# A change to a kernel

A Trainium2 kernel in raw Bass. Each change is traced through the code before it is run; then its result is given, and at the end why.

## The inputs

From the reference program:

~~~python
kernel_name = 'mk_seq_postln_d1_jaxref_r4_b56138'
_drawn_inputs = setup_inputs
def setup_inputs(seed: int=0):
    np.random.seed(seed)
    _w = jnp.asarray
    def _L0_attn_setup():
        import jax, jax.numpy as jnp
        import numpy as np
        import math
        D_MODEL = 512
        NUM_HEADS = 16
        HEAD_DIM = D_MODEL // NUM_HEADS
        key = jax.random.key(seed)
        k_x, k_wqkv, k_bqkv, k_wo, k_bo = jax.random.split(key, 5)
        B, S = (2, 512)
        scale = 1.0 / math.sqrt(D_MODEL)
        return {'x': jax.random.normal(k_x, (B, S, D_MODEL), dtype=jnp.float32), 'w_qkv': jax.random.normal(k_wqkv, (3 * D_MODEL, D_MODEL), dtype=jnp.float32) * scale, 'b_qkv': jax.random.normal(k_bqkv, (3 * D_MODEL,), dtype=jnp.float32) * 0.01, 'w_out': jax.random.normal(k_wo, (D_MODEL, D_MODEL), dtype=jnp.float32) * scale, 'b_out': jax.random.normal(k_bo, (D_MODEL,), dtype=jnp.float32) * 0.01}
    _L0_attn_in = _L0_attn_setup()
    def _L0_ffn_setup():
        import jax, jax.numpy as jnp
        import numpy as np
        ZERO_POINT = 128.0
        def _dequant(wq, scale):
            return (wq.astype(jnp.float32) - ZERO_POINT) * scale[:, None]
        key = jax.random.key(seed)
        ks = jax.random.split(key, 7)
        H, I = (512, 2048)
        B, S = (2, 512)
        hidden_state = jax.random.normal(ks[0], (B, S, H), dtype=jnp.float32)
        gate_w = jax.random.randint(ks[1], (I, H), 0, 64, dtype=jnp.int32)
        up_w = jax.random.randint(ks[2], (I, H), 0, 64, dtype=jnp.int32)
        down_w = jax.random.randint(ks[3], (H, I), 0, 64, dtype=jnp.int32)
        gate_scale = jax.random.uniform(ks[4], (I,), dtype=jnp.float32) * 0.02
        up_scale = jax.random.uniform(ks[5], (I,), dtype=jnp.float32) * 0.02
        down_scale = jax.random.uniform(ks[6], (H,), dtype=jnp.float32) * 0.02
        return {'hidden_state': hidden_state, 'gate_w': gate_w, 'gate_scale': gate_scale, 'up_w': up_w, 'up_scale': up_scale, 'down_w': down_w, 'down_scale': down_scale}
    _L0_ffn_in = _L0_ffn_setup()
    _d = {'L0_attn_x': _L0_attn_in['x'], 'L0_attn_w_qkv': _L0_attn_in['w_qkv'], 'L0_attn_b_qkv': _L0_attn_in['b_qkv'], 'L0_attn_w_out': _L0_attn_in['w_out'], 'L0_attn_b_out': _L0_attn_in['b_out'], 'L0_ffn_gate_w': _L0_ffn_in['gate_w'], 'L0_ffn_gate_scale': _L0_ffn_in['gate_scale'], 'L0_ffn_up_w': _L0_ffn_in['up_w'], 'L0_ffn_up_scale': _L0_ffn_in['up_scale'], 'L0_ffn_down_w': _L0_ffn_in['down_w'], 'L0_ffn_down_scale': _L0_ffn_in['down_scale']}
    _x0 = _d['L0_attn_x']
    _d['L0_attn_x'] = jax.random.normal(jax.random.fold_in(jax.random.key(seed), 1), (4, 512, 512), dtype=_x0.dtype)
    del _x0
    return _d
def setup_inputs(seed=0):
    import zlib
    import numpy as np
    out = dict(_drawn_inputs(seed))
    spreads = {}
    factors = {}
    for name, (base, spread) in spreads.items():
        noise = np.random.default_rng([zlib.crc32(name.encode()), seed]).standard_normal(out[name].shape)
        drawn = base * np.exp(spread * noise) if base else spread * noise
        out[name] = jnp.asarray(drawn.astype(out[name].dtype))
    for name, factor in factors.items():
        out[name] = (out[name] * factor).astype(out[name].dtype)
    return out
~~~

## The kernel

This version passes the check below. Parts that the changes do not touch are left out, as marked.

~~~python
import concourse.bass as bass
from concourse import mybir
from contextlib import ExitStack
from itertools import chain
def postln_block_kernel(nc: bass.Bass, x, w_qkv, b_qkv, w_out, b_out, gate_w, gate_scale, up_w, up_scale,
                        down_w, down_scale, out):
    F32, F32R, I32, U32 = mybir.dt.float32, mybir.dt.float32r, mybir.dt.int32, mybir.dt.uint32
    BF16 = mybir.dt.bfloat16
    ALU, ACT = mybir.AluOpType, mybir.ActivationFunctionType
    P = 128
    B, S, D = x.shape
    HD = 32
    H = D // HD
    I = gate_w.shape[0]
    ND = D // P
    NT = S // P
    NI = I // P
    HG = P // HD
    NG = H // HG
    NE = 3 * D
    QH = NT // 2
    GROUPS = B * NG
    SCALE = float(HD) ** -0.5
    EPS = 1e-5
    ZERO_POINT = 128.0
    EXACT = 257
    FLOOR = -3.0e38
    TPR = 4
    STEPS = 16
    SCORE_STEPS = {0: (0, (2,)), 3: (0, (3,)), 8: (1, (0, 1))}
    PER_GROUP = len(SCORE_STEPS)
    MAX_STEPS = {0: (0, 2, (0, 1, 2, 3)), 3: (0, 3, (0, 1)), 4: (0, 3, (2, 3)),
                 8: (1, 0, (0, 1, 2, 3)), 9: (1, 1, (0, 1)), 10: (1, 1, (2, 3))}
    EXP_STEPS = {1: (0, 2, (0, 1)), 2: (0, 2, (2, 3)), 4: (0, 3, (0, 1)), 5: (0, 3, (2, 3)),
                 9: (1, 0, (0, 1)), 10: (1, 0, (2, 3)), 11: (1, 1, (0, 1)), 13: (1, 1, (2, 3))}
    def tasks_of(hf):
        pairs = [(hf, kb, heads, (QH * hf, QH * hf + 1)) for kb in range(QH * hf + 1) for heads in ((0, 1), (2, 3))]
        return pairs + [(hf, QH * hf + 1, tuple(range(HG)), (QH * hf + 1,))]
    TASKS = tasks_of(0) + tasks_of(1)
    BLOCKS = len(TASKS)
    TASK_STEPS = [0, 0, 2, 8, 8, 10, 10, 12, 12, 15]
    PRODUCTS = [(0, 1), (2,), (3, 4), (5, 6), (7, 8), (9,)]
    PRODUCT_STEPS = [8, 8, 12, 12, STEPS, STEPS]
    INVERSE_STEP = 15
    SLOTS = 6
    X_STEPS = [4, 4, 6, 6]
    W_TILES = [(kind, n) for n in range(2) for kind in "qk"] + [("v", t) for t in range(NT)] + [
        (kind, n) for n in range(2, NG) for kind in "qk"] + [("o", n) for n in range(ND)]
    NW = len(W_TILES)
    W_STEPS = {(0, 4): 8, (0, 7): 9, (1, 2): 12, (1, 4): 10, (1, 7): 11, (1, 9): 13, (1, 13): 14, (2, 2): 15}
    W_ORDER = list(range(8)) + [W_STEPS[at] for at in sorted(W_STEPS)]
    def w_tile(kind, n):
        return W_TILES.index((kind, n))
    def w_row(i):
        kind, n = W_TILES[i]
        return "qkvo".index(kind) * D + n * P
    MM = 3 * ND
    LAST = B - 1
    EVEN = [8, 0, 0, 4, 0, 4, 8, 0, 6, 0, 6, 0, 6, 0, 0, 6]
    def filling(G):
# ... lines 61 to 70 left out
        if g == 3:
            return ([("v", b + 1, 0), ("v", b + 1, 1)] + ahead, EVEN) if b < LAST else ([], [0] * STEPS)
        before = [("o", b - 1, t) for t in range(QH, NT)] if b > 0 else []
        jobs = before + ahead
        counts, skip = list(EVEN), 2 * MM - len(before) * MM
        for s in range(STEPS):
            taken = min(skip, counts[s])
            counts[s], skip = counts[s] - taken, skip - taken
            counts[s] = max(0, min(counts[s], MM * len(jobs) - sum(counts[:s])))
        return jobs, counts
    def tasks_at(s):
        return [i for i in range(BLOCKS) if TASK_STEPS[i] == s]
    def products_at(s):
        return [m for m in range(len(PRODUCTS)) if PRODUCT_STEPS[m] == s]
    def x_at(G, s):
        return [t for t in range(NT) if X_STEPS[t] == s] if G % NG == 2 else []
    FILLING = [filling(G) for G in range(GROUPS)]
    ENDED = {}
    for G, (jobs, counts) in enumerate(FILLING):
        for n, job in enumerate(jobs):
            step = next(s for s in range(STEPS) if sum(counts[:s + 1]) >= MM * (n + 1))
            ENDED.setdefault(G * STEPS + step + 1, []).append(job)
    WORK = 3
    PLACE = {}
    class Banks:
        def __init__(self):
            self.uses, self.ended, self.busy, self.now = [0] * WORK, list(range(-WORK, 0)), {}, 0
        def start(self, job):
            free = [i for i in range(WORK) if i not in self.busy.values()]
            i = min(free, key=lambda n: self.ended[n])
            PLACE[job] = (i, self.uses[i])
            self.uses[i] += 1
            self.busy[job] = i
        def end(self, job):
            self.now += 1
            self.ended[self.busy.pop(job)] = self.now
        def whole(self, *jobs):
            for job in jobs:
                self.start(job)
                self.end(job)
        def part(self, jobs, done, count):
            for n in range(done, done + count):
                if n % MM == 0:
                    self.start(jobs[n // MM])
                if n % MM == MM - 1:
                    self.end(jobs[n // MM])
# ... lines 117 to 119 left out
    for G, (jobs, counts) in enumerate(FILLING):
        for s in range(STEPS):
            for i in tasks_at(s):
                banks.whole(("t", G, i))
# ... lines 124 to 135 left out
    y1_dram = nc.dram_tensor("y1_scratch", (B * S, D), F32, kind="Internal").ap()
    gate_short = nc.dram_tensor("gate_short", (I, D), BF16, kind="Internal").ap()
    up_short = nc.dram_tensor("up_short", (I, D), BF16, kind="Internal").ap()
    down_short = nc.dram_tensor("down_short", (D, I), BF16, kind="Internal").ap()
    x_v = x.rearrange("b (t p) d -> b p t d", p=P)
    y1_v = y1_dram.rearrange("(b t p) d -> b p t d", p=P, t=NT)
    out_v = out.rearrange("b (t p) d -> b p t d", p=P)
    assert NI // TPR == B
    scan_v = [w.rearrange("(r t p) c -> r p t c", p=P, t=TPR) for w in (gate_w, up_w)] + [
        down_w.rearrange("(t p) (r c) -> r p t c", p=P, c=TPR * P)]
    gate_v = gate_w.rearrange("(i p) d -> i p d", p=P)
    up_v = up_w.rearrange("(i p) d -> i p d", p=P)
    down_v = down_w.rearrange("(t p) (r c) -> r t p c", p=P, c=TPR * P)
    FIRST_PIECES = [("g", 0), ("u", 0), ("g", 1), ("u", 1)] + [("d", 0, t) for t in range(ND)]
    def pieces_at(i):
        r, t = i // TPR + 1, i % TPR
        return ([("g", i + 2), ("u", i + 2)] if i + 2 < NI else []) + [("d", r, t) if r < NI // TPR else ("y", t)]
    PIECES = FIRST_PIECES + [p for i in range(NI) for p in pieces_at(i)]
    WEIGHTS = [p for p in PIECES if p[0] != "y"]
    INTS = 2
    HIDS = NT
    HELD = [NI - 1, NI - 5, NI - 6, NI - 10]
    MORE_FIRST, KEPT_FIRST = HELD[-1], NI - HIDS
    LEVEL_FRONT, LEVEL_INVERSE, LEVEL_PROBS = 40, 16, 24
    SHIFTS = 2
    CHUNKS = NI // TPR
    TURNS = list(range(9)) + [("y", 0)] + list(range(9, 12)) + [("y", 2)] + list(range(12, NI))
    LOADS = len(scan_v) * B
    PER_SCAN = 2
    SCAN_FIRST = 2
    SCAN_AT = [(SCAN_FIRST, 10), (SCAN_FIRST, 14)] + [(SCAN_FIRST + n, s) for n in range(1, LOADS) for s in (6, 14)]
    def of_batch(view, b):
        return view[bass.ds(b, 1)].rearrange("o p t d -> (o p) t d")
    ctx = ExitStack()
    with ctx:
        def sb(name, shape, dt=F32, where=ctx):
            return where.enter_context(nc.sbuf_tensor(name, shape, dt))
        def sem(name):
            return ctx.enter_context(nc.semaphore(name))
        ident = sb("ident", [P, P])
        x_tok = sb("x_tok", [P, NT, D])
        xT_hi = sb("xT_hi", [P, ND, S], F32R)
        xT_lo = sb("xT_lo", [P, ND, S], F32R)
        z_tok = sb("z_tok", [P, NT, D])
        scan_rows = sb("scan_rows", [P, 1])
        scan_top = sb("scan_top", [1, 1])
        wide_flag = sb("wide_flag", [1, 1], I32)
        ln_stat = sb("ln_stat", [P, NT, 6])
        ln_mv = sb("ln_mv", [P, NT, 2])
        ln_var = sb("ln_var", [P, NT])
        ln_rstd = sb("ln_rstd", [P, NT])
        half_power = sb("half_power", [P, NT])
        minus_zero = sb("minus_zero", [P, 1])
        sb("level_front", [P, LEVEL_FRONT])
        front = ExitStack()
        w_stage = sb("w_stage", [P, NW, D], F32, front)
        front.close()
        att = ExitStack()
        attT_hi, attT_lo, v_tok = [None] * 2, [None] * 2, [None] * 2
        attT_hi[1] = sb("attT_hi1", [P, NG, S], F32R, att)
        attT_lo[1] = sb("attT_lo1", [P, NG, S], F32R, att)
        v_tok[1] = sb("v_tok1", [P, NT, D], F32, att)
        scan_buf = sb("scan_buf", [P, NT, D], F32, att)
        attT_hi[0] = sb("attT_hi0", [P, NG, S], F32R, att)
        attT_lo[0] = sb("attT_lo0", [P, NG, S], F32R, att)
        v_tok[0] = sb("v_tok0", [P, NT, D], F32, att)
        q_sb = [sb(f"q_sb{i}", [P, S], F32, att) for i in range(2)]
        k_sb = [sb(f"k_sb{i}", [P, S], F32, att) for i in range(2)]
        wT_hi = sb("wT_hi", [P, ND, NE + D], F32R, att)
        wT_lo = sb("wT_lo", [P, ND, NE + D], F32R, att)
        causal = sb("causal", [P, S], F32, att)
        neg_max = sb("neg_max", [P, NT, HG], F32, att)
        row_sum = sb("row_sum", [P, NT, HG], F32, att)
        inv_sum = sb("inv_sum", [P, NT, HG], F32, att)
        sb("level_inverse", [P, LEVEL_INVERSE], F32, att)
        inv_wide = sb("inv_wide", [P, NT, HG, HD], F32, att)
        attT = sb("attT", [P, S], F32, att)
        scan_sums = sb("scan_sums", [P, LOADS * PER_SCAN], F32, att)
        minus_exact = sb("minus_exact", [P, 1], F32, att)
        bias_qk = sb("bias_qk", [P, 2 * NG], F32, att)
        bias_v = sb("bias_v", [P, D], F32, att)
        bias_o = sb("bias_o", [P, D], F32, att)
        sb("level_probs", [P, LEVEL_PROBS], F32, att)
        P_WIDTH = [(qb + 1) * P for qb in range(NT)]
        probs = [sb(f"probs{qb}", [P, HG, P_WIDTH[qb]], F32, att) for qb in range(NT)]
        probsT = sb("probsT", [P, SLOTS, HG * P], F32, att)
        att.close()
        ffn = ExitStack()
        hid_hi = sb("hid_hi", [P, HIDS, S], F32R, ffn)
        hid_lo = sb("hid_lo", [P, HIDS, S], F32R, ffn)
        third = ExitStack()
        stage_2 = sb("stage_2", [P, 3, ND, TPR * P], BF16, third)
        third.close()
        yT_next = sb("yT_next", [P, ND, S], F32, ffn)
        d_scaled = sb("d_scaled", [P, NT, D], F32, ffn)
        kept = ExitStack()
        hid_hi_more = sb("hid_hi_more", [P, KEPT_FIRST - MORE_FIRST, S], F32R, kept)
        hid_lo_more = sb("hid_lo_more", [P, KEPT_FIRST - MORE_FIRST, S], F32R, kept)
        kept.close()
        stage_0 = sb("stage_0", [P, 3, ND, TPR * P], BF16, ffn)
        stage_1 = sb("stage_1", [P, 3, ND, TPR * P], BF16, ffn)
        stage = [stage_0, stage_1, stage_2, stage_0]
        w_int = sb("w_int", [P, INTS, D], I32, ffn)
        d_scale = sb("d_scale", [P, D], F32, ffn)
        g_scale = sb("g_scale", [P, NI], F32, ffn)
        u_scale = sb("u_scale", [P, NI], F32, ffn)
        SPARE = D - 2 * NI
        sb("spare", [P, SPARE], F32, ffn)
        gateT = sb("gateT", [P, ND, I], F32R, ffn)
        upT = sb("upT", [P, ND, I], F32R, ffn)
        downT = sb("downT", [P, NI, D], F32R, ffn)
        silu = sb("silu", [P, 2, S], F32, ffn)
        hid = sb("hid", [P, 2, S], F32, ffn)
        w_shift = sb("w_shift", [P, SHIFTS, D], F32, ffn)
        ffn.close()
        raw = ExitStack()
        sb("ahead_of_weights", [P, 2 * HIDS * S + ND * S + (NT + INTS + 1) * D + 3 * ND * TPR * P + 2 * NI + SPARE], F32, raw)
        gateT_wide = sb("gateT_wide", [P, ND, I], F32, raw)
        upT_wide = sb("upT_wide", [P, ND, I], F32, raw)
        downT_wide = sb("downT_wide", [P, NI, D], F32, raw)
        raw.close()
        exact_weights, wide_weights = (gateT, upT, downT), (gateT_wide, upT_wide, downT_wide)
        bank = [ctx.enter_context(nc.psum_tensor(f"bank{i}", [P, 512], F32)) for i in range(8)]
        score, work, pv_acc = bank[0:HG], bank[HG:HG + WORK], bank[HG + WORK]
        gate_acc, up_acc, down_acc = bank[0:4:2], bank[1:4:2], bank[4:8]
        piece_bank = [gate_acc[1], up_acc[1]]
# ... lines 262 to 275 left out
        x_hi_done = sem("x_hi_done")
        score_full = [sem(f"score_full{j}") for j in range(HG)]
        max_done = sem("max_done")
        exp_done = sem("exp_done")
# ... lines 280 to 324 left out
        def wait_alone(eng, sem, value):
            value = eng.to_reg(value) if not isinstance(value, int) else value
            eng.wait_ge(consts_ready, 1)
            eng.wait_ge(sem, value)
        def turns_of(ahead):
            return TURNS if ahead else list(range(NI))
        def piece_place(piece, weights):
            gateT, upT, downT = weights
            kind, n = piece[:2]
            if kind == "g":
                return gateT[:, :, n * P:(n + 1) * P]
            if kind == "u":
                return upT[:, :, n * P:(n + 1) * P]
            if kind == "d":
                return downT[:, TPR * n:TPR * (n + 1), piece[2] * P:(piece[2] + 1) * P]
            return yT_next[:, n, :].rearrange("p (t q) -> p t q", t=NT)
        def hid_place(b, i):
            if isinstance(b, int) and b == LAST and MORE_FIRST <= i < KEPT_FIRST:
                return hid_hi_more[:, i - MORE_FIRST, :], hid_lo_more[:, i - MORE_FIRST, :]
            return hid_hi[:, i % HIDS, :], hid_lo[:, i % HIDS, :]
        def full_by(n, weights):
            return n + 1 if weights is wide_weights else sum(piece[0] == "y" for piece in PIECES[:n + 1])
        def piece_evicted(piece):
            if piece[0] == "y":
                return yT_kept, piece[1] + 1
            return fw_placed, WEIGHTS.index(piece) + 1
        def wait_full(eng, *job):
            i, n = PLACE[job]
            eng.wait_ge(work_full[i], n + 1)
        def wait_drained(eng, *job):
            i, n = PLACE[job]
            eng.wait_ge(work_drained[i], n + 1)
        def bank_of(*job):
            return work[PLACE[job][0]]
        def drained_of(*job):
            return work_drained[PLACE[job][0]]
        def evict_task(eng, G, i, copy):
            wait_full(eng, "t", G, i)
            copy(probsT[:, (G * BLOCKS + i) % SLOTS, :], bank_of("t", G, i)[:, :]).then_inc(drained_of("t", G, i), 1)
        def residual(b):
            return scan_buf if b == LAST else z_tok
# ... lines 366 to 368 left out
            def load_w(i):
                kind, n = W_TILES[i]
                src = w_out[n * P:(n + 1) * P, :] if kind == "o" else w_qkv[w_row(i):w_row(i) + P, :]
                sp.dma_start(w_stage[:, i, :], src).then_inc(w_loaded[i], 16)
            def load_x(t):
                sp.dma_start(x_tok[:, t, :], x_v[0][:, t, :]).then_inc(x_first[t], 16)
# ... lines 375 to 389 left out
            def load_x_ahead(b):
                for t in range(NT):
                    wait_full(sp, "x", b - 1, t)
                if b < B:
                    sp.dma_start(x_tok[:, :, :], x_v[b]).then_inc(x_loaded, 16)
                else:
                    sp.wait_ge(y1_stored, 16 * NT)
                    sp.dma_start(x_tok[:, :, :], y1_v[0]).then_inc(x_loaded, 16)
            load_x_ahead(1)
            def store_y1(b):
                for t in range(NT):
                    sp.wait_ge(y1_done, b * NT + t + 1)
                    sp.dma_start(y1_v[b][:, t, :], z_tok[:, t, :]).then_inc(y1_stored, 16)
            def load_scan(n):
                if n == 0:
                    wait_full(sp, "w", NW - 1)
                else:
                    sp.wait_ge(scanned, n * PER_SCAN)
                sp.dma_start(scan_buf[:, :, :].bitcast(I32),
                             scan_v[n % len(scan_v)][n // len(scan_v)]).then_inc(scan_loaded, 16)
            def load_short(r):
                sp.wait_ge(short_ready[r], 48)
                rows = slice(r * TPR * P, (r + 1) * TPR * P)
                for c in range(ND):
                    cols = slice(c * P, (c + 1) * P)
                    sp.dma_start(stage[r][:, 0, c, :], gate_short[rows, cols], transpose=True).then_inc(staged[0][r], 16)
                for c in range(ND):
                    cols = slice(c * P, (c + 1) * P)
                    sp.dma_start(stage[r][:, 1, c, :], up_short[rows, cols], transpose=True).then_inc(staged[1][r], 16)
                for t in range(TPR):
                    cols = slice((r * TPR + t) * P, (r * TPR + t + 1) * P)
                    sp.dma_start(stage[r][:, 2, t, :], down_short[:, cols], transpose=True).then_inc(staged[2][r], 16)
# ... lines 422 to 459 left out
            def store_out(b):
                for t in range(NT):
                    wait_alone(sp, out_done, b * NT + t + 1)
                    sp.dma_start(of_batch(out_v, b)[:, t, :], z_tok[:, t, :]).then_inc(out_stored, 16)
            def ffn_batch(b, ahead):
                if ahead:
                    wait_alone(sp, yT_kept, b * ND)
                    sp.dma_start(x_tok[:, :, :], of_batch(y1_v, b + 1)).then_inc(y_loaded, 16)
                store_out(b - 1)
                wait_alone(sp, out_stored, b * (16 * NT))
                sp.dma_start(z_tok[:, :, :], of_batch(y1_v, b)).then_inc(r_loaded, 16)
# ... lines 471 to 476 left out
        def _(pool):
# ... lines 478 to 487 left out
            def root(b, var, rstd):
                pool.wait_ge(var, b + 1)
                nc.gpsimd.tensor_tensor(ln_rstd[:, :], ln_var[:, :], half_power[:, :], ALU.pow).then_inc(rstd, 1)
            def apply_norm(b, t):
                if t == 0:
                    root(b, var_done, rstd_done)
                    wait_alone(pool, rstd_done, b + 1)
                nc.gpsimd.tensor_scalar(z_tok[:, t, :], z_tok[:, t, :], ln_mv[:, t, 0:1], ln_rstd[:, t:t + 1],
                                        ALU.subtract, ALU.mult).then_inc(y1_done, 1)
            def att_lo(G):
                b, g = divmod(G, NG)
                pool.wait_ge(att_hi_done, G + 1)
                nc.gpsimd.tensor_tensor(attT_lo[b % 2][:, g, :], attT[:, :], attT_hi[b % 2][:, g, :].bitcast(F32),
                                        ALU.subtract).then_inc(att_ready, 1)
            def widen_inverse(G):
                wait_alone(pool, inv_done, 2 * (G + 1))
                nc.gpsimd.tensor_copy(inv_wide[:, :, :, :], inv_sum[:, :, :].unsqueeze(3).broadcast_to(
                    (P, NT, HG, HD))).then_inc(inv_widened, 1)
            def add_bias(b):
                pool.wait_ge(bias_o_loaded, 16)
                pool.wait_ge(z_loaded, b * 16 + 16)
                for t in range(NT):
                    last = nc.gpsimd.tensor_tensor(residual(b)[:, t, :], residual(b)[:, t, :], bias_o[:, :], ALU.add)
                last.then_inc(res_ready, 1)
            def shorten(n):
                r, kind = divmod(n, 3)
                part = slice(r * TPR * P, (r + 1) * TPR * P)
                if kind == 0:
                    nc.gpsimd.dma_start(gate_short[part, :], gate_w[part, :]).then_inc(short_ready[r], 16)
                if kind == 1:
                    nc.gpsimd.dma_start(up_short[part, :], up_w[part, :]).then_inc(short_ready[r], 16)
                if kind == 2:
                    nc.gpsimd.dma_start(down_short[:, part], down_w[:, part]).then_inc(short_ready[r], 16)
            def choose_path():
                pool.wait_ge(scan_rows_done, 1)
                nc.gpsimd.tensor_reduce(scan_top[:, :], scan_rows[:, :], mybir.AxisListType.XYZWC, ALU.max).then_inc(scan_top_done, 1)
                pool.wait_ge(scan_top_done, 1)
                nc.gpsimd.tensor_scalar(wide_flag[:, :], scan_top[:, :], 0.0, None, ALU.is_gt).then_inc(scan_done, 1)
# ... lines 526 to 563 left out
        def _(act):
            act.wait_ge(consts_ready, 1)
            nc.scalar.activation(ln_rstd[:, :], half_power[:, :], ACT.Exp).then_inc(act_warm, 1)
            def w_hi(i):
                wait_full(act, "w", i)
                nc.scalar.activation(wT_hi[:, :, w_row(i):w_row(i) + P],
                                     bank_of("w", i)[:, :].rearrange("p (c e) -> p c e", c=ND),
                                     ACT.Copy).then_inc(w_hi_done, 1)
            def x_hi(b, t):
                wait_full(act, "x", b, t)
                nc.scalar.activation(xT_hi[:, :, t * P:(t + 1) * P],
                                     bank_of("x", b, t)[:, :].rearrange("p (c q) -> p c q", c=ND),
                                     ACT.Copy).then_inc(x_hi_done, 1)
            def exponential(G, qb, j):
                act.wait_ge(max_done, (G * NT + qb) * HG + j + 1)
                nc.scalar.activation(probs[qb][:, j, :], probs[qb][:, j, :], ACT.Exp, bias=neg_max[:, qb, j:j + 1],
                                     scale=-1.0, accum_out=row_sum[:, qb, j:j + 1]).then_inc(exp_done, 1)
            def keep_inverse(G):
                wait_full(act, "r", G)
                if G > 0:
                    act.wait_ge(att_ready, G)
                nc.scalar.activation(attT[:, :], bank_of("r", G)[:, :], ACT.Copy).then_inc(drained_of("r", G), 1)
            def att_hi(G):
                b, g = divmod(G, NG)
                act.wait_ge(normed, G + 1)
                nc.scalar.activation(attT_hi[b % 2][:, g, :], attT[:, :], ACT.Copy).then_inc(att_hi_done, 1)
            def scan(n):
                act.wait_ge(scan_loaded, (n // PER_SCAN + 1) * 16)
                w = NT // PER_SCAN
                t = n % PER_SCAN * w
                rows = scan_buf[:, t:t + w, :].rearrange("p t d -> p (t d)")
                nc.scalar.activation(rows, rows.bitcast(U32), ACT.Relu, bias=minus_exact[:, 0:1],
                                     accum_out=scan_sums[:, n:n + 1]).then_inc(scanned, 1)
# ... lines 597 to 632 left out
            def widen_piece(piece):
                kind = "gud".index(piece[0])
                if kind == 2:
                    r, t = piece[1:]
                    act.wait_ge(staged[kind][r], 16 * TPR)
                    nc.scalar.activation(downT[:, r * TPR + t, :], stage[r][:, kind, t, :], ACT.Identity,
                                         bias=minus_zero[:, 0:1]).then_inc(piece_evicted(piece)[0], 1)
                else:
                    r, t = divmod(piece[1], TPR)
                    act.wait_ge(staged[kind][r], 16 * ND)
                    nc.scalar.activation(piece_place(piece, exact_weights), stage[r][:, kind, :, t * P:(t + 1) * P],
                                         ACT.Identity, bias=minus_zero[:, 0:1]).then_inc(piece_evicted(piece)[0], 1)
            def shift_piece(m):
                act.wait_ge(fw_loaded[m % INTS], 16 * (m // INTS + 1))
                if m >= SHIFTS:
                    act.wait_ge(piece_full, PIECES.index(WEIGHTS[m - SHIFTS]) + 1)
                nc.scalar.activation(w_shift[:, m % SHIFTS, :], w_int[:, m % INTS, :], ACT.Identity,
                                     bias=minus_zero[:, 0:1]).then_inc(fw_shifted, 1)
# ... lines 651 to 665 left out
            def gate_out(b, i, bank):
                act.wait_ge(gate_full, b * NI + i + 1)
                nc.scalar.activation(silu[:, i % 2, :], bank[:, :], ACT.Silu,
                                     scale=g_scale[:, i:i + 1]).then_inc(silu_done, 1)
            def hidden_hi(b, i):
                act.wait_ge(hid_done, b * NI + i + 1)
                nc.scalar.activation(hid_place(b, i)[0], hid[:, i % 2, :], ACT.Copy).then_inc(hid_hi_done, 1)
            def y_hi(b):
                act.wait_ge(up_full, (b + 1) * NI)
                for c in range(ND):
                    act.wait_ge(yT_kept, b * ND + c + 1)
                    nc.scalar.activation(xT_hi[:, c, :], yT_next[:, c, :], ACT.Copy).then_inc(yT_hi_done, 1)
# ... lines 678 to 718 left out
        def _(dve):
# ... lines 720 to 722 left out
            def w_lo(i):
                dve.wait_ge(w_hi_done, W_ORDER.index(i) + 1)
                cols = slice(w_row(i), w_row(i) + P)
                nc.vector.tensor_tensor(wT_lo[:, :, cols], bank_of("w", i)[:, :].rearrange("p (c e) -> p c e", c=ND),
                                        wT_hi[:, :, cols].bitcast(F32), ALU.subtract).then_inc(drained_of("w", i), 1)
            def x_lo(b, t):
                dve.wait_ge(x_hi_done, b * NT + t + 1)
                tok = slice(t * P, (t + 1) * P)
                nc.vector.tensor_tensor(xT_lo[:, :, tok], bank_of("x", b, t)[:, :].rearrange("p (c q) -> p c q", c=ND),
                                        xT_hi[:, :, tok].bitcast(F32), ALU.subtract).then_inc(drained_of("x", b, t), 1)
            def queries_or_keys(kind, G):
                wait_full(dve, kind, G)
                chunk = "qk".index(kind) * NG + G % NG
                nc.vector.tensor_scalar((q_sb, k_sb)["qk".index(kind)][G % 2][:, :], bank_of(kind, G)[:, :],
                                        bias_qk[:, chunk:chunk + 1], None, ALU.add).then_inc(drained_of(kind, G), 1)
            def values(b, t):
                wait_full(dve, "v", b, t)
                nc.vector.tensor_tensor(v_tok[b % 2][:, t, :], bank_of("v", b, t)[:, :], bias_v[:, :],
                                        ALU.add).then_inc(drained_of("v", b, t), 1)
            def tile_max(G, qb, j):
                w = P_WIDTH[qb]
                first = P_WIDTH[0] if qb == 1 else 0
                dve.wait_ge(score_full[j], G * PER_GROUP + max(qb - 1, 0) + 1)
                nc.vector.tensor_tensor_reduce(
                    out=probs[qb][:, j, :], in0=score[j][:, first:first + w], in1=causal[:, S - w:S], scale=-SCALE, scalar=-FLOOR,
                    op0=ALU.add, op1=ALU.min, accum_out=neg_max[:, qb, j:j + 1]).then_inc(max_done, 1)
            def inverse_sum(G, hf):
                qbs = slice(QH * hf, QH * (hf + 1))
                dve.wait_ge(exp_done, (G * NT + QH * (hf + 1)) * HG)
                nc.vector.reciprocal(inv_sum[:, qbs, :], row_sum[:, qbs, :]).then_inc(inv_done, 1)
            def normalise(G):
                wait_drained(dve, "r", G)
                dve.wait_ge(pv_full, G + 1)
                nc.vector.tensor_tensor(attT[:, :], pv_acc[:, :], attT[:, :], ALU.mult).then_inc(normed, 1)
            def statistics(b, t, stat, mv):
                nc.vector.bn_stats(ln_stat[:, t, :], z_tok[:, t, :]).then_inc(stat, 1)
                wait_alone(dve, stat, b * NT + t + 1)
                nc.vector.bn_aggr(ln_mv[:, t, :], ln_stat[:, t, :]).then_inc(mv, 1)
            def variance(b, mv, var):
                dve.wait_ge(mv, (b + 1) * NT)
                nc.vector.tensor_scalar(ln_var[:, :], ln_mv[:, :, 1], EPS, None, ALU.add).then_inc(var, 1)
            def apply_norm(b, t, rstd, done):
                dve.wait_ge(rstd, b + 1)
                nc.vector.tensor_scalar(z_tok[:, t, :], z_tok[:, t, :], ln_mv[:, t, 0:1], ln_rstd[:, t:t + 1],
                                        ALU.subtract, ALU.mult).then_inc(done, 1)
            def outputs(b, t):
                wait_full(dve, "o", b, t)
                if t == 0:
                    dve.wait_ge(res_ready, b + 1)
                    if b == LAST:
                        dve.wait_ge(y1_stored, 16 * b * NT)
                nc.vector.tensor_tensor(z_tok[:, t, :], bank_of("o", b, t)[:, :], residual(b)[:, t, :],
                                        ALU.add).then_inc(drained_of("o", b, t), 1)
            def output_statistics(b, t):
                wait_drained(dve, "o", b, t)
                statistics(b, t, stat_done, mv_done)
            def take(job):
                if job[0] in "qk":
                    queries_or_keys(*job)
                if job[0] == "v":
                    values(*job[1:])
                if job[0] == "o":
                    outputs(*job[1:])
# ... lines 786 to 840 left out
            def hidden(b, i, bank):
                dve.wait_ge(up_full, b * NI + i + 1)
                dve.wait_ge(silu_done, b * NI + i + 1)
                nc.vector.scalar_tensor_tensor(out=hid[:, i % 2, :], in0=bank[:, :], scalar=u_scale[:, i:i + 1],
                                               in1=silu[:, i % 2, :], op0=ALU.mult, op1=ALU.mult).then_inc(hid_done, 1)
                dve.wait_ge(hid_hi_done, b * NI + i + 1)
                hi, lo = hid_place(b, i)
                nc.vector.tensor_tensor(lo, hid[:, i % 2, :], hi.bitcast(F32), ALU.subtract).then_inc(hid_ready, 1)
            def y_lo(b):
                for c in range(ND):
                    dve.wait_ge(yT_hi_done, b * ND + c + 1)
                    nc.vector.tensor_tensor(xT_lo[:, c, :], yT_next[:, c, :], xT_hi[:, c, :].bitcast(F32),
                                            ALU.subtract).then_inc(yT_done, 1)
            def drain_down(b, t):
                dve.wait_ge(down_full, LAST * NI + t + 1 if isinstance(b, int) and b == LAST else (b + 1) * NI)
                nc.vector.tensor_tensor(d_scaled[:, t, :], down_acc[t][:, :], d_scale[:, :], ALU.mult).then_inc(d_done, 1)
            def add_residual(b, t):
                dve.wait_ge(d_done, b * NT + t + 2)
                nc.vector.tensor_tensor(z_tok[:, t, :], d_scaled[:, t, :], z_tok[:, t, :], ALU.add).then_inc(z2_done, 1)
                dve.wait_ge(z2_done, b * NT + t + 1)
                statistics(b, t, stat2_done, mv2_done)
            def finish(b):
                dve.wait_ge(r_loaded, b * 16 + 16)
                for t in range(NT):
                    add_residual(b, t)
                    yield
                variance(b, mv2_done, var2_done)
                yield
                for t in range(NT):
                    apply_norm(b, t, rstd2_done, out_done)
                    yield
# ... lines 872 to 878 left out
            def ffn_batch(b, ahead):
                steps = finish(b - 1)
                for n, i in enumerate(turns_of(ahead)):
                    if not isinstance(i, tuple):
                        hidden(b, i, up_acc[n % 2])
                        next(steps, None)
                if ahead:
                    y_lo(b)
                    for t in range(NT):
                        drain_down(b, t)
# ... lines 889 to 901 left out
        def _(pe):
            pe.wait_ge(consts_ready, 1)
            def bank_for(*job):
                i, n = PLACE[job]
                if n > 0:
                    pe.wait_ge(work_drained[i], n)
                return work[i]
            def full_of(*job):
                return work_full[PLACE[job][0]]
            def transpose_weights(i):
                pe.wait_ge(w_loaded[i], 16)
                acc = bank_for("w", i)
                for c in range(ND):
                    last = nc.tensor.transpose(acc[:, c * P:(c + 1) * P], w_stage[:, i, c * P:(c + 1) * P], ident[:, :])
                last.then_inc(full_of("w", i), 1)
            def transpose_x(b, t):
                if b == 0:
                    pe.wait_ge(x_first[t], 16)
                elif t == 0:
                    pe.wait_ge(x_loaded, b * 16)
                acc = bank_for("x", b, t)
                for c in range(ND):
                    last = nc.tensor.transpose(acc[:, c * P:(c + 1) * P], x_tok[:, t, c * P:(c + 1) * P], ident[:, :])
                last.then_inc(full_of("x", b, t), 1)
            def project(kind, G):
                b, g = divmod(G, NG)
                if g == 0 and kind == "q" and b > 0:
                    for t in range(NT):
                        wait_drained(pe, "x", b, t)
                if b == 0 and G > 0:
                    wait_drained(pe, "w", w_tile(kind, g))
                acc = bank_for(kind, G)
                e = slice(w_row(w_tile(kind, g)), w_row(w_tile(kind, g)) + P)
                terms = [(wT_hi, xT_hi), (wT_lo, xT_hi), (wT_hi, xT_lo)]
                order = ([(c, n) for n in range(3) for c in range(ND)] if G == 0 else
                         [(c, n) for c in range(ND) for n in range(3)])
                for at, (c, n) in enumerate(order):
                    if G == 0 and c == 0:
                        if n == 0:
                            pe.wait_ge(x_hi_done, NT)
# ... lines 942 to 947 left out
                    w, xT = terms[n]
                    last = nc.tensor.matmul(acc[:, :], w[:, c, e], xT[:, c, :], start=at == 0, stop=at == MM - 1)
                    if at == MM - 1:
                        last.then_inc(full_of(kind, G), 1)
                    yield
            def project_values(b, t):
                wait_drained(pe, "x", b, t)
                if b == 0 and t == 0:
                    for n in range(NT):
                        wait_drained(pe, "w", w_tile("v", n))
                acc = bank_for("v", b, t)
                tok = slice(t * P, (t + 1) * P)
                for c in range(ND):
                    for n, (a, w) in enumerate(((xT_hi, wT_hi), (xT_hi, wT_lo), (xT_lo, wT_hi))):
                        last = nc.tensor.matmul(acc[:, :], a[:, c, tok], w[:, c, 2 * D:3 * D], start=c == 0 and n == 0,
                                                stop=c == ND - 1 and n == 2)
                        if c == ND - 1 and n == 2:
                            last.then_inc(full_of("v", b, t), 1)
                        yield
            def project_out(b, t):
                if b == 0 and t == 0:
                    for n in range(ND):
                        wait_drained(pe, "w", w_tile("o", n))
                acc = bank_for("o", b, t)
                tok = slice(t * P, (t + 1) * P)
                att_hi, att_lo = attT_hi[b % 2], attT_lo[b % 2]
                for c in range(NG):
                    if t == 0:
                        pe.wait_ge(att_ready, b * NG + c + 1)
                    for n, (a, w) in enumerate(((att_hi, wT_hi), (att_hi, wT_lo), (att_lo, wT_hi))):
                        last = nc.tensor.matmul(acc[:, :], a[:, c, tok], w[:, c, NE:NE + D], start=c == 0 and n == 0,
                                                stop=c == NG - 1 and n == 2)
                        if c == NG - 1 and n == 2:
                            last.then_inc(full_of("o", b, t), 1)
                        yield
            def products(job):
                if job[0] in "qk":
                    return project(*job)
                return project_values(*job[1:]) if job[0] == "v" else project_out(*job[1:])
            def scores(G, qbs):
                if qbs[0] == 0:
                    wait_drained(pe, "q", G)
                    wait_drained(pe, "k", G)
                if G > 0 or qbs[0] > 0:
                    pe.wait_ge(max_done, (G * NT + qbs[0]) * HG)
                first = 0
                for qb in qbs:
                    w = P_WIDTH[qb]
                    for j in range(HG):
                        rows = slice(j * HD, (j + 1) * HD)
                        last = nc.tensor.matmul(score[j][:, first:first + w], q_sb[G % 2][rows, qb * P:(qb + 1) * P],
                                                k_sb[G % 2][rows, 0:w], start=True, stop=True)
                        if qb == qbs[-1]:
                            last.then_inc(score_full[j], 1)
                    first += w
            def transpose_task(G, i):
                hf, kb, heads, qbs = TASKS[i]
                if i == 0 or TASKS[i - 1][0] != hf:
                    pe.wait_ge(exp_done, (G * NT + QH * hf + 1) * HG + HG // 2)
                elif i == 1 or TASKS[i - 2][0] != hf:
                    pe.wait_ge(exp_done, (G * NT + QH * hf + 2) * HG)
                acc = bank_for("t", G, i)
                blocks = [(j, qb) for j in heads for qb in qbs]
                for m, (j, qb) in enumerate(blocks):
                    last = nc.tensor.transpose(acc[:, m * P:(m + 1) * P], probs[qb][:, j, kb * P:(kb + 1) * P],
                                               ident[:, :])
                last.then_inc(full_of("t", G, i), 1)
            def weighted_values(G, m):
                b, g = divmod(G, NG)
                if m == 0 and G > 0:
                    pe.wait_ge(normed, G)
                hf, kb, _, qbs = TASKS[PRODUCTS[m][0]]
                if g == 0:
                    wait_drained(pe, "v", b, kb)
                for i in PRODUCTS[m]:
                    wait_drained(pe, "t", G, i)
                q = slice(qbs[0] * P, (qbs[-1] + 1) * P)
                w = len(qbs) * P
                for j in range(HG):
                    i = next(i for i in PRODUCTS[m] if j in TASKS[i][2])
                    first_col = TASKS[i][2].index(j) * w
                    h = g * HG + j
                    last = nc.tensor.matmul(pv_acc[j * HD:(j + 1) * HD, q], v_tok[b % 2][:, kb, h * HD:(h + 1) * HD],
                                            probsT[:, (G * BLOCKS + i) % SLOTS, first_col:first_col + w],
                                            start=kb == 0, stop=kb == qbs[-1])
                if m == len(PRODUCTS) - 1:
                    last.then_inc(pv_full, 1)
            def transpose_inverse(G):
                acc = bank_for("r", G)
                pe.wait_ge(inv_widened, G + 1)
                for qb in range(NT):
                    last = nc.tensor.transpose(acc[:, qb * P:(qb + 1) * P],
                                               inv_wide[:, qb, :, :].rearrange("p j d -> p (j d)"), ident[:, :])
                last.then_inc(full_of("r", G), 1)
            transpose_x(0, 0)
            transpose_weights(0)
            transpose_x(0, 1)
            transpose_x(0, 2)
            transpose_x(0, 3)
            transpose_weights(1)
            for kind in "qk":
                for _ in project(kind, 0):
                    pass
            transpose_weights(2)
            transpose_weights(3)
            scores(0, (0, 1))
            for n, kind in enumerate("qk"):
                for _ in project(kind, 1):
                    pass
                transpose_weights(2 * n + 4)
                transpose_weights(2 * n + 5)
            for G in range(GROUPS):
                b, g = divmod(G, NG)
                jobs, counts = FILLING[G]
                between_tasks = chain(*(products(job) for job in jobs))
                for s in range(STEPS):
                    if s in SCORE_STEPS:
                        ahead, qbs = SCORE_STEPS[s]
                        if G + ahead < GROUPS:
                            scores(G + ahead, qbs)
                    for i in tasks_at(s):
                        transpose_task(G, i)
                    for t in x_at(G, s):
                        transpose_x(b + 1, t)
                    if (G, s) in W_STEPS:
                        transpose_weights(W_STEPS[G, s])
                    if s == INVERSE_STEP:
                        transpose_inverse(G)
                    for m in products_at(STEPS) if s == 0 and G > 0 else ():
                        weighted_values(G - 1, m)
                    for m in products_at(s):
                        weighted_values(G, m)
                    for _ in range(counts[s]):
                        next(between_tasks)
                for _ in between_tasks:
                    pass
            for m in products_at(STEPS):
                weighted_values(GROUPS - 1, m)
            outs = [project_out(B - 1, t) for t in range(NT)]
            for t in range(NT - 1):
                for _ in range(MM - 3):
                    next(outs[t])
            for out_t in outs:
                for _ in out_t:
                    pass
            def ffn(weights, form):
                w_gate, w_up, w_down = weights
                short = weights is exact_weights
                def transpose_y(b, c, acc):
                    if c == 0:
                        pe.wait_ge(y_loaded, b * 16)
                    for t in range(NT):
                        last = nc.tensor.transpose(acc[:, t * P:(t + 1) * P], x_tok[:, t, c * P:(c + 1) * P], ident[:, :])
                    return last
                def transpose_piece(n):
                    piece = PIECES[n]
                    if short and piece[0] != "y":
                        return
                    if n >= 2:
                        pe.wait_ge(*piece_evicted(PIECES[n - 2]))
                    acc = piece_bank[n % 2]
                    if piece[0] == "y":
                        transpose_y(1, piece[1], acc).then_inc(piece_full, 1)
                        return
                    m = WEIGHTS.index(piece)
                    pe.wait_ge(fw_shifted, m + 1)
                    for c in range(TPR):
                        last = nc.tensor.transpose(acc[:, c * P:(c + 1) * P], w_shift[:, m % SHIFTS, c * P:(c + 1) * P],
                                                   ident[:, :])
                    last.then_inc(piece_full, 1)
                def gate_up(b, i, n, arrived):
                    cols = slice(i * P, (i + 1) * P)
                    for kind, w, acc, full in (("g", w_gate, gate_acc, gate_full), ("u", w_up, up_acc, up_full)):
                        if isinstance(b, int) and b == 0:
                            pe.wait_ge(*piece_evicted((kind, i)))
                        for c in range(ND):
                            if i == 0 and kind == "g":
                                arrived(c)
                            nc.tensor.matmul(acc[n][:, :], w[:, c, cols], form(xT_hi[:, c, :]), start=c == 0, stop=False)
                            last = nc.tensor.matmul(acc[n][:, :], w[:, c, cols], form(xT_lo[:, c, :]), start=False, stop=c == ND - 1)
                        last.then_inc(full, 1)
                def down_block(b, i, t):
                    tok = slice(t * P, (t + 1) * P)
                    hi, lo = hid_place(b, i)
                    nc.tensor.matmul(down_acc[t][:, :], form(hi[:, tok]), w_down[:, i, :], start=i == 0, stop=False)
                    return nc.tensor.matmul(down_acc[t][:, :], form(lo[:, tok]), w_down[:, i, :], start=False,
                                            stop=i == NI - 1)
                def down(b, i):
                    pe.wait_ge(hid_ready, b * NI + i + 1)
                    if i == 0:
                        pe.wait_ge(d_done, b * NT + 1)
                        if isinstance(b, int) and b == 0:
                            for t in range(NT):
                                wait_drained(pe, "o", B - 1, t)
                            pe.wait_ge(normed, GROUPS)
                    if isinstance(b, int) and b == LAST:
                        for t in range(NT):
                            if i < HELD[t]:
                                down_block(b, i, t)
                        return
                    for t in range(NT):
                        last = down_block(b, i, t)
                    last.then_inc(down_full, 1)
                pe.wait_ge(max_done, GROUPS * NT * HG)
                n = 0
                for piece in FIRST_PIECES:
                    transpose_piece(n)
                    n += 1
                for i in range(NI):
                    if i >= 1:
                        pe.wait_ge(hid_done, i)
                    gate_up(0, i, 0, lambda c: [wait_drained(pe, "x", B, t) for t in range(NT)] if c == 0 else None)
                    for piece in pieces_at(i)[:-1]:
                        transpose_piece(n)
                        n += 1
                    if i >= 1:
                        r, t = divmod(i - 1, TPR)
                        pe.wait_ge(*piece_evicted(("d", r, t if short else ND - 1)))
                        down(0, i - 1)
                    transpose_piece(n)
# ... lines 1168 to 1171 left out
                def ffn_batch(b, ahead):
                    turns = turns_of(ahead)
                    for n, i in enumerate(turns):
                        if n >= 2:
                            before = turns[n - 2]
                            if isinstance(before, tuple):
                                pe.wait_ge(yT_kept, b * ND + before[1] + 2)
                            else:
                                pe.wait_ge(hid_done, b * NI + before + 1)
                        if isinstance(i, tuple):
# ... lines 1182 to 1196 left out
                for t in range(NT):
                    for i in range(HELD[t] if t < NT - 1 else HELD[1], NI):
                        last = down_block(LAST, i, t)
                    last.then_inc(down_full, 1)
            pe.wait_ge(scan_done, 1)
            wide = pe.value_load(wide_flag[0:1, 0:1], min_val=0, max_val=1)
# ... lines 1203 to 1206 left out
_INS = ['L0_attn_x', 'L0_attn_w_qkv', 'L0_attn_b_qkv', 'L0_attn_w_out', 'L0_attn_b_out', 'L0_ffn_gate_w',
        'L0_ffn_gate_scale', 'L0_ffn_up_w', 'L0_ffn_up_scale', 'L0_ffn_down_w', 'L0_ffn_down_scale']
def kernel(**inputs):
# ... lines 1210 to 1215 left out
    for name in _INS:
        a = _np.ascontiguousarray(inputs[name])
        arrays[f"in_{name}_dram"] = a
        args.append(nc.dram_tensor(f"in_{name}_dram", a.shape, _mybir.dt.from_np(a.dtype), kind="ExternalInput").ap())
    shape = inputs['L0_attn_x'].shape
    args.append(nc.dram_tensor("out_0_dram", shape, _mybir.dt.float32, kind="ExternalOutput").ap())
# ... lines 1222 to 1225 left out
~~~

## The check

Each version is built for the chip and then run in the instruction-level simulator with its race detector on. The run must end, and the outputs must be finite and agree with the reference within bounds. A version can fail by a data race, a semaphore race, a deadlock, NaN or inf, wrong values, a read of memory that it has not written, or a refusal by the build. The simulator fills memory that was never written with NaN and refuses most reads of bytes that still belong to an earlier tile.

## Change 1, to the kernel above

~~~diff
--- before.py
+++ after.py
@@ -172,6 +172,9 @@
             return where.enter_context(nc.sbuf_tensor(name, shape, dt))
         def sem(name):
             return ctx.enter_context(nc.semaphore(name))
+        unit = ExitStack()
+        unit_r = sb("unit_r", [P, P], F32R, unit)
+        unit.close()
         ident = sb("ident", [P, P])
         x_tok = sb("x_tok", [P, NT, D])
         xT_hi = sb("xT_hi", [P, ND, S], F32R)
@@ -217,6 +220,9 @@
         bias_o = sb("bias_o", [P, D], F32, att)
         sb("level_probs", [P, LEVEL_PROBS], F32, att)
         P_WIDTH = [(qb + 1) * P for qb in range(NT)]
+        raw_probs = ExitStack()
+        probs_r = [sb(f"probs_r{qb}", [P, HG, P_WIDTH[qb]], F32R, raw_probs) for qb in range(NT)]
+        raw_probs.close()
         probs = [sb(f"probs{qb}", [P, HG, P_WIDTH[qb]], F32, att) for qb in range(NT)]
         probsT = sb("probsT", [P, SLOTS, HG * P], F32, att)
         att.close()
@@ -1009,8 +1015,8 @@
                 acc = bank_for("t", G, i)
                 blocks = [(j, qb) for j in heads for qb in qbs]
                 for m, (j, qb) in enumerate(blocks):
-                    last = nc.tensor.transpose(acc[:, m * P:(m + 1) * P], probs[qb][:, j, kb * P:(kb + 1) * P],
-                                               ident[:, :])
+                    last = nc.tensor.transpose(acc[:, m * P:(m + 1) * P].bitcast(F32R),
+                                               probs_r[qb][:, j, kb * P:(kb + 1) * P], unit_r[:, :])
                 last.then_inc(full_of("t", G, i), 1)
             def weighted_values(G, m):
                 b, g = divmod(G, NG)
~~~

### Trace

1. The diff, hunk by hunk.
 - Hunk 1 adds `unit_r`, [128, 128] F32R, on a stack closed at once, ahead of `ident` [128, 128] F32.
 - Hunk 2 adds `probs_r[0..3]`, [128, 4, 128/256/384/512] F32R, on a stack closed at once, ahead of `probs[0..3]` of the same shapes.
 - Hunk 3 changes the operands in `transpose_task`: `acc` viewed as F32R, input `probs_r[qb]`, identity `unit_r`. Banks 4 to 6 and semaphores `exp_done`, `work_full` and `work_drained` keep their lines.

2. Does `unit_r` lie on `ident`? It takes 128*4 = 512 bytes per partition, `unit.close()` returns them, and the next allocation is `ident`, also 512 bytes. The kernel already takes this form: `front.close()` is followed by `att` buffers over `w_stage`, and `raw` sets `gateT_wide` over `gateT` by counting words. No later address moves and peak space does not grow.

3. Do the four `probs_r` tiles lie on the four `probs` tiles? Per partition their sizes are 2048, 4096, 6144 and 8192 bytes, in the same order in both lists. The start is the point after `level_probs` for both. At closing, 20480 bytes come back and `probs` takes the same 20480. `probsT` starts where it did.

4. Who writes these bytes? Nothing writes under the names `probs_r` or `unit_r`. `tile_max` writes `probs[qb][:, j, :]`, then `exponential` rewrites it in place and increments `exp_done`. The identity's writer is in left-out lines, but `pe.wait_ge(consts_ready, 1)` opens the PE stream, and old transposes of x and w read `ident` after it. The bytes are therefore written; only the name differs. A build check that follows F32R producers by name would find no writer for either alias; the printed lines do not show such a check.

5. Are reads still ordered? For G=0, task 0 (hf 0) waits `exp_done >= 4 + 2 = 6`, covering qb 0 whole and heads 0, 1 of qb 1, which is what task 0 reads with heads (0, 1) and qbs (0, 1). Task 1 waits 8, covering heads 2, 3. Task 3 (hf 1) waits (2+1)*4+2 = 14, covering qb 2 and heads 0, 1 of qb 3; task 4 waits 16. At G=15, task 3 waits (60+3)*4+2 = 254 of 256. No needed value is above the final count and no wait was removed.

6. Can a later group overwrite `probs` while the alias is being read? `tile_max` for G+1 waits on `score_full`, which PE raises in its own stream. Scores for G+1 qb 0 and 1 are issued at step 8, after tasks 0 to 2 at steps 0 and 2; those for qb 2 come at step 0 of G+1, after the last task at step 15. Task 3 and 4 at step 8 read qb 2 and 3, untouched by the first set. PE matmuls complete in program order, as the Trainium skill's TensorE page states, so a later score's increment follows the earlier transposes. A faster transpose does not weaken that.

7. Is the output legal? A block is 128 columns of 4 bytes, four blocks fill 2048 bytes, one bank. The last task of hf 0 has four blocks at one qb; each pair task has 2*2 = 4. The Trainium skill's PSUM page says a transpose writes its input dtype uncast; input and output are both F32R and 4 bytes wide. `evict_task` reads the whole bank as F32 and writes F32 `probsT`. The 1- and 2-byte slot rule does not apply. Flags only matter to accumulation; each of these columns is written once.

8. Are values kept? The identity holds 0 and 1, exact at any precision. `probs` holds full F32 exponentials, while elsewhere the kernel splits into `hi` and `lo` before F32R products, so F32R multiplication loses bits. Would the transpose lose them? The statement "uncast" points to data passing through, which would leave the results unchanged. The skill does not say whether an F32R transpose rounds its input. If it did, weights in 0..1 would change by a small relative amount, and `row_sum` would remain unrounded, so a mild error averaged over keys would remain before two normalisations. The tolerance is not printed.

9. Does `weighted_values` receive a changed dtype? It reads `probsT` F32 with `v_tok` F32, so there is no mixed pair. Slot index `(G * BLOCKS + i) % SLOTS` is unchanged.

10. Weighing: placement, ordering and bank size close. The riskiest access is the read of unrounded `probs` bytes through `probs_r`; ordering closes at the `exp_done` waits, and value preservation rests on transposes writing uncast. What stays open is a builder rule on F32R producers, then small rounding. A pass is the forecast.

Verdict before the run: it passes the check (chance of passing: 69 in 100).

### Result

The version read memory that it had not written, or went out of bounds.

~~~text
RuntimeError: Attempt to read data for sbuf tensor unit_r (id: 6) accessed memory that's potentially conflicting with
  - ident (line 172, 
~~~

## Why change 1 failed

Another version passed the same check. Against the failing version:

~~~diff
--- before.py
+++ after.py
@@ -172,9 +172,6 @@
             return where.enter_context(nc.sbuf_tensor(name, shape, dt))
         def sem(name):
             return ctx.enter_context(nc.semaphore(name))
-        unit = ExitStack()
-        unit_r = sb("unit_r", [P, P], F32R, unit)
-        unit.close()
         ident = sb("ident", [P, P])
         x_tok = sb("x_tok", [P, NT, D])
         xT_hi = sb("xT_hi", [P, ND, S], F32R)
@@ -220,9 +217,6 @@
         bias_o = sb("bias_o", [P, D], F32, att)
         sb("level_probs", [P, LEVEL_PROBS], F32, att)
         P_WIDTH = [(qb + 1) * P for qb in range(NT)]
-        raw_probs = ExitStack()
-        probs_r = [sb(f"probs_r{qb}", [P, HG, P_WIDTH[qb]], F32R, raw_probs) for qb in range(NT)]
-        raw_probs.close()
         probs = [sb(f"probs{qb}", [P, HG, P_WIDTH[qb]], F32, att) for qb in range(NT)]
         probsT = sb("probsT", [P, SLOTS, HG * P], F32, att)
         att.close()
@@ -1015,8 +1009,8 @@
                 acc = bank_for("t", G, i)
                 blocks = [(j, qb) for j in heads for qb in qbs]
                 for m, (j, qb) in enumerate(blocks):
-                    last = nc.tensor.transpose(acc[:, m * P:(m + 1) * P].bitcast(F32R),
-                                               probs_r[qb][:, j, kb * P:(kb + 1) * P], unit_r[:, :])
+                    last = nc.tensor.transpose(acc[:, m * P:(m + 1) * P], probs[qb][:, j, kb * P:(kb + 1) * P],
+                                               ident[:, :])
                 last.then_inc(full_of("t", G, i), 1)
             def weighted_values(G, m):
                 b, g = divmod(G, NG)
@@ -1067,7 +1061,11 @@
                 jobs, counts = FILLING[G]
                 between_tasks = chain(*(products(job) for job in jobs))
                 for s in range(STEPS):
+                    for m in products_at(STEPS) if s == 0 and G > 0 else ():
+                        weighted_values(G - 1, m)
                     if s in SCORE_STEPS:
+                        for m in products_at(s):
+                            weighted_values(G, m)
                         ahead, qbs = SCORE_STEPS[s]
                         if G + ahead < GROUPS:
                             scores(G + ahead, qbs)
@@ -1079,9 +1077,7 @@
                         transpose_weights(W_STEPS[G, s])
                     if s == INVERSE_STEP:
                         transpose_inverse(G)
-                    for m in products_at(STEPS) if s == 0 and G > 0 else ():
-                        weighted_values(G - 1, m)
-                    for m in products_at(s):
+                    for m in products_at(s) if s not in SCORE_STEPS else ():
                         weighted_values(G, m)
                     for _ in range(counts[s]):
                         next(between_tasks)
~~~

`unit.close()` returns the 512 bytes of `unit_r` (128 columns of 4 bytes), and `ident = sb("ident", [P, P])` then takes them. The identity is written and used as `ident`; no printed line writes `unit_r`. The first `transpose_task(0, 0)` reads `unit_r[:, :]`, and the simulator refuses, because those bytes belong to `ident`, the tensor the message names. The deciding rule is in the check text and the message: most reads of bytes that still belong to another tile are refused, whatever value they hold, and this read of `unit_r` is one of them. `probs_r` too is read under a name that nothing writes: `tile_max` and `exponential` write only `probs`. Whether that read would be refused was not run.

The repair removes both aliases and again reads `probs[qb]` and `ident`. This removes the cause and also gives up the F32R transpose. Its moved `weighted_values` calls play no part.

On a chip the operand is an address and a pattern, `consts_ready` and the `exp_done` waits order the reads, and the bytes match, so the alias read alone points to a checker-only objection. Whether an F32R transpose keeps the low bits of unrounded `probs` is not run.

The trace in hindsight. Step 4 went wrong. It noted that "Nothing writes under the names `probs_r` or `unit_r`", then closed with "The bytes are therefore written; only the name differs". The stated check refuses most reads of bytes that belong to another tile, so for `unit_r` the name was the deciding fact; the step looked instead to a possible F32R producer check in the build. Step 10 carried the error on: it counted placement as closed, named the read through `probs_r` the riskiest access, and left the read of `unit_r` off the list of what stays open.

Step 2 leaned on a false likeness. `gateT_wide` does overlie `gateT`, but `piece_place(piece, weights)` and `w_gate, w_up, w_down = weights` choose the set by name, so the printed code writes and reads a chosen set under one name. `w_stage` is likewise filled by `load_w` and read by `transpose_weights` under its own name. Comparing writer and reader names for `unit_r` would have shown the difference.

Steps 3, 5 and 6 recount correctly (20480 bytes; waits of 6, 8, 14, 16 and 254). The rounding doubt of step 8 does not arise in the passing version's task transposes, which read F32 operands.

To carry over. To carry over, when a raw Bass change adds a second tensor over live bytes to change their dtype, check that the bytes are written under that tensor's own name before its first read; for most reads, matching addresses and ordered waits do not satisfy the simulator's ownership check.
